# A change to a kernel

A Trainium2 kernel in raw Bass. Each change is traced through the code before it is run; then its result is given, and at the end why.

## The inputs

The reference program's inputs, by name, type and shape:

~~~text
x: float32 [8, 512, 256]
ctx_1024: float32 [8, 512, 256]
L0_attn_Wq: float32 [256, 256]
L0_attn_bq: float32 [256]
L0_attn_Wk: float32 [256, 256]
L0_attn_bk: float32 [256]
L0_attn_Wv: float32 [256, 256]
L0_attn_bv: float32 [256]
L0_attn_Wp: float32 [256, 256]
L0_attn_bp: float32 [256]
L0_xattn_W_Q: float32 [16, 256, 64]
L0_xattn_W_K: float32 [16, 256, 64]
L0_xattn_W_V: float32 [16, 256, 64]
L0_xattn_W_O: float32 [16, 64, 256]
L0_xattn_b_Q: float32 [16, 64]
L0_xattn_b_K: float32 [16, 64]
L0_xattn_b_V: float32 [16, 64]
L0_xattn_b_O: float32 [256]
L0_ffn_Wg: float32 [8, 256]
L0_ffn_W1: float32 [8, 512, 256]
L0_ffn_b1: float32 [8, 512]
L0_ffn_W2: float32 [8, 512, 256]
L0_ffn_b2: float32 [8, 512]
L0_ffn_W3: float32 [8, 256, 512]
L0_ffn_b3: float32 [8, 256]
~~~

## The kernel

This version passes the check below. Parts that the changes do not touch are left out, as marked.

~~~python
from contextlib import ExitStack
import numpy as np
import concourse.bass as bass
from concourse import mybir
F32 = mybir.dt.float32
F32R = mybir.dt.float32r
BF16 = mybir.dt.bfloat16
FP8 = mybir.dt.float8e4
U32 = mybir.dt.uint32
I32 = mybir.dt.int32
ALU = mybir.AluOpType
ACT = mybir.ActivationFunctionType
AX_X = mybir.AxisListType.X
P = 128
NB, SEQ, DIM = 8, 512, 256
TOK = NB * SEQ
TT = SEQ // P
DC = DIM // P
LIN_D = 16
HEADS, HD = 16, 64
PAIRS = HEADS // 2
INNER = HEADS * HD
UNITS = HEADS * TT
ORDER = (3, 0, 2, 1)
NE, FF, TOPK = 8, 512, 2
FC = FF // P
ROWTILES = TOK // P
MOE_TILES = TOK * TOPK // P + NE - 1
LIST_COLS = MOE_TILES + 2
HOT = 8
POOL_HOT = 5
DUMP = TOK * TOPK
GT = 2
GROUPS = ROWTILES // GT
DEPTH = 8
STORES = 4
ROWBUFS = 4
LOOK = 6
BUFS = 8
EPS = 1e-5
FAR = 1e30
C_IDENT, C_TRI, C_BLOCK, C_IOTA, C_LANE = 0, P, 2 * P, 3 * P, 4 * P
C_CODE = C_LANE + 8
C_MASK = C_CODE + ROWTILES
C_COLS = C_MASK + SEQ
# ... lines 46 to 63 left out
def unit(u):
    return u // (2 * TT), ORDER[u // 2 % TT], u % 2
def at(i, per, k):
    return i * per + k
TABLE_OWN = ([(2 * TT * p + 1, "V", p + 1) for p in range(PAIRS - 1)]
             + [(2 * TT * p + n, job, p + 2) for p in range(PAIRS - 2) for n, job in ((3, "K"), (6, "Q"))])
TABLE_TAIL = [(3, "wo", 0), (4, "wo", 1), (6, "wo", 2), (8, "wo", 3), (15, "x2T", 0), (18, "x2T", 1), (21, "gate", 0)]
TABLE_NEXT = [(12, "kv", 0), (13, "kv", 1), (19, "kv", 2), (20, "kv", 3), (23, "q", 0), (26, "q", 1), (28, "vTk", 0),
# ... lines 72 to 74 left out
    def __init__(self, i, base, norms, own=True, tail=True, ahead=True):
        self.i, self.base = i, base
        self.own, self.tail, self.ahead = own, tail, ahead
        self.tail_norm, self.ahead_norm = norms, norms + (1 if tail else 0)
        self.table = sorted(TABLE_OWN * own + TABLE_TAIL * tail + TABLE_NEXT * ahead)
    def number(self, job, k=0):
        return self.base + [(j, n) for _, j, n in self.table if j not in "KQ"].index((job, k))
    def slot(self, u):
        return [(job, k) for s, job, k in self.table if s == u]
def in_bank7(table):
    return sum(job not in "KQ" for _, job, _ in table)
PER_ROUND = in_bank7(TABLE_OWN + TABLE_TAIL + TABLE_NEXT)
BEFORE_0 = in_bank7(TABLE_NEXT) - in_bank7(TABLE_TAIL)
def kq_events(job, k):
    return 2 * k + (1 if job == "K" else 2) + (2 * PAIRS if k < 2 else 0)
def prologue():
    return Round(-1, 0, 0, own=False, tail=False)
def first_round():
    return Round(0, in_bank7(TABLE_NEXT), 1, tail=False)
def middle_round(i):
    return Round(i, i * PER_ROUND + BEFORE_0, i * 2)
def last_round():
    return Round(NB - 1, (NB - 1) * PER_ROUND + BEFORE_0, 2 * NB - 2, ahead=False)
def epilogue():
    return Round(NB, NB * PER_ROUND - in_bank7(TABLE_TAIL), 2 * NB - 1, own=False, ahead=False)
PRODUCTS = NB * PER_ROUND
PRODUCT_BANKS = (7, 3)
REST_BANKS = (4, 5, 6)
def bank_of(number):
    return PRODUCT_BANKS[number % len(PRODUCT_BANKS)]
def score_bank(r, u):
    return at(r.i + 1, UNITS, u) % 3
def decoder_kernel(nc, x, xT, cT, Wq, Wk, Wv, Wp, bq, bk, bv, bp, WQ, WK, WV, WO, bQ, bK, bV, bO,
                   WgT, W1T, b1, W2T, b2, W3T, b3, consts, out):
    x2_d = nc.dram_tensor("x2_rows", (TOK, DIM + TOPK), F32, kind="Internal").ap()
    sum_d = nc.dram_tensor("sum_rows", (TOK + P, DIM), F32, kind="Internal").ap()
    with ExitStack() as ctx:
        def sb(name, shape, dt=F32):
            return ctx.enter_context(nc.sbuf_tensor(name, shape, dt))
        def sem(name):
            return ctx.enter_context(nc.semaphore(name))
        PS = ctx.enter_context(nc.psum_tensor("PS", [P, 8, 512], F32))
# ... lines 117 to 124 left out
        ZH, ZL = (w1H[:, n * PAIRS * SEQ:(n + 1) * PAIRS * SEQ].rearrange("p (a b) -> p a b", b=SEQ) for n in range(2))
        QH, QL, KH, KL = (w2H[:, n * 2 * SEQ:(n + 1) * 2 * SEQ].rearrange("p (a b) -> p a b", b=SEQ) for n in range(4))
# ... lines 127 to 129 left out
        ARENA = 32 * 1024 + 520
        with nc.sbuf_tensor("arena", [P, ARENA], F32) as arena:
# ... lines 132 to 136 left out
        def view(stage, *shape, dt=F32):
            n = int(np.prod(shape)) * (4 if dt in (F32, F32R, U32, I32) else 2 if dt == BF16 else 1) // 4
            a = used[stage]
            used[stage] += n
            assert used[stage] <= ARENA, used
            v = arena[:, a:a + n]
            if dt != F32:
                v = v.bitcast(dt)
            if len(shape) > 1:
                names = "abc"[:len(shape)]
                v = v.rearrange(f"p ({' '.join(names)}) -> p {' '.join(names)}",
                                **dict(zip(names[1:], shape[1:])))
            return v
# ... lines 150 to 162 left out
        EARLY = used[0]
# ... lines 164 to 168 left out
        q_s = view(0, DC, SEQ)
        x2T_s = q_s
        x1_s = view(0, TT, DIM)
        stats, mv, rstd = view(0, TT, 8), view(0, TT, 2), view(0, TT)
        stats1, mv1, rstd1 = view(0, TT, 8), view(0, TT, 2), view(0, TT)
        V_s = view(0, 2, TT, P)
        prob = view(0, BUFS, SEQ)
        smin, ssum, sinv = view(0, BUFS), view(0, BUFS), view(0, BUFS)
        PT = [view(0, TT, SEQ) for _ in range(4)]
        wO_raw = PT[0].rearrange("p a b -> p (a b)").rearrange("p (a b) -> p a b", b=DIM)
        stage_w = [prob[:, n * BUFS // 2:(n + 1) * BUFS // 2].rearrange("p a b -> p (a b)") for n in range(2)]
        w1_raw, w2_raw = view(1, NE * DC * FF), view(1, NE * DC * FF)
        W2_EARLY = (EARLY - NE * DC * FF) // (DC * FF)
        xgT_space = view(1, 4 * DIM)
        w3_sb = view(1, NE * FC * DIM)
        b3_b = view(1, NE * DIM)
        mark = used[1]
        top = view(1, ROWTILES, NE)
        topi = view(1, ROWTILES, NE, dt=U32)
        choice = view(1, TOPK, ROWTILES)
        lane_hot = view(1, 2, HOT, P, dt=BF16)
        used[1] -= 2 * HOT * P // 2
        past = xgT_space[:, 0:LIST_COLS * NE].rearrange("p (t e) -> p t e", e=NE)
        onehot = view(1, TOPK, ROWTILES * NE)
        run_a, run_b = view(1, ROWTILES, NE), view(1, ROWTILES, NE)
        both_b = view(1, ROWTILES * NE, dt=BF16)
        before = view(1, ROWTILES, NE)
        etiles, etiles_i = view(1, NE), view(1, NE, dt=I32)
        cum_a, cum_b = view(1, NE), view(1, NE)
        slot = view(1, TOPK, ROWTILES)
        slot_i, tile_i, lane_i = (view(1, TOPK * ROWTILES, dt=I32) for _ in range(3))
        tile_f, lane_f = view(1, TOPK * ROWTILES), view(1, TOPK * ROWTILES)
        tile_hot, code_hot = view(1, 2, HOT, LIST_COLS), view(1, 2, HOT, 2 * LIST_COLS, dt=BF16)
        hi_s, code, empty = view(1, LIST_COLS), view(1, LIST_COLS), view(1, LIST_COLS)
        expert_f = view(1, LIST_COLS)
        expert = sb("expert", [P, LIST_COLS], I32)
        gather_l = sb("gather_l", [P, LIST_COLS], U32)
        scatter_l = sb("scatter_l", [P, LIST_COLS], U32)
        choice_hot, choice_sum = sb("choice_hot", [P, LIST_COLS, TOPK]), sb("choice_sum", [P, TOPK])
        neg_ident = sb("neg_ident", [P, P], F32R)
        slot_gate = sb("slot_gate", [P, LIST_COLS])
        code_i, entry_i, part_i = (view(1, LIST_COLS, dt=I32) for _ in range(3))
        gap, gate_a, gate_b = (view(1, ROWTILES) for _ in range(3))
        used[1] = mark
        xg = view(1, ROWBUFS, DIM + TOPK)
        b1_t, b2_t = view(1, 2, FF), view(1, 2, FF)
        g_s, v_s = view(1, 2, FF), view(1, 2, FF)
        yo = view(1, 2, DIM)
        used[1] = 0
        xx, oo = view(1, DEPTH, GT, DIM), view(1, STORES, GT, DIM)
        stats4, mv4, rstd4 = view(1, DEPTH, GT, 8), view(1, DEPTH, GT, 2), view(1, DEPTH, GT)
        s_const, s_wq, s_wlin, s_wo = sem("const_in"), sem("wq_in"), sem("lin_weights_in"), sem("wo_in")
        s_wraw = [sem(f"raw_weights_in{q}") for q in range(4)]
        s_w1, s_w2, s_w2end, s_w3 = sem("w1_in"), sem("w2_in"), sem("w2_end_in"), sem("w3_b3_in")
        s_b = [sem(f"tile_bias_in{h}") for h in range(2)]
        s_negI = sem("neg_ident")
        s_wOH, s_wOL = sem("wO_rounded"), sem("wO_rest")
        r_w1h, r_w1l, r_w2h, r_w2l = sem("w1_rounded"), sem("w1_rest"), sem("w2_rounded"), sem("w2_rest")
        s_cb, s_wexp, s_wmag, s_wadd, s_wcvt = sem("consts_bf16"), sem("w_exponents"), sem("w_magic"), sem("w_added"), sem("w_rounded")
        s_nbQ, s_wscaled = sem("scaled_bQ"), sem("scaled_WQ")
        s_xT, s_xr, s_cT, s_x2out = sem("xT_in"), sem("x_rows_in"), sem("ctx_in"), sem("x2_out")
        p7, x7 = sem("product_mm"), [sem(f"product_read{h}") for h in range(2)]
        d_z = sem("Z_rest")
        p_kq, a_h, d_l = sem("KQ_mm"), sem("KQ_rounded"), sem("KQ_rest")
        p_s, p_t, p_z = sem("score_mm"), sem("probT_mm"), sem("z_mm")
        a_k, a_e, a_t = sem("k_exp_relu"), sem("exp_done"), sem("probT0_sb")
        d_kf, d_qf, d_ce, d_cm = sem("k_feat"), sem("q_feat"), sem("ctx_exponents"), sem("ctx_magic")
        d_st, d_mv, d_x1, d_xq, d_x2 = sem("ln_stats"), sem("ln_mean_var"), sem("x1_rows"), sem("x1q_rows"), sem("x2_rows_sb")
        d_min, d_inv, d_t, a_z = sem("row_min"), sem("row_inv"), sem("probT1_sb"), sem("Z_rounded")
        g_ca, g_cq, g_res, g_ve, g_rs, g_n, g_res2 = sem("ctx_added"), sem("ctx_rounded"), sem("x_plus_bias"), sem("var_eps"), sem("rstd"), sem("prob_normed"), sem("x1_plus_bias")
        r_d, r_e, r_pre, r_hot, r_list, r_tab = sem("route_dve"), sem("route_exp"), sem("prefix_mm"), sem("hot_ready"), sem("list_mm"), sem("tables_ready")
        r_gap = sem("logit_gap")
        r_lane, r_tile, r_low, r_high = sem("lane_hot"), sem("tile_hot"), sem("code_low"), sem("code_high")
        s_sum, s_gate = sem("sum_rows_set"), sem("gates_out")
        m_in, m_out = [sem(f"tokens_in{h}") for h in range(ROWBUFS)], [sem(f"rows_out{h}") for h in range(2)]
        c_in, s_out = [sem(f"mix_in{h}") for h in range(DEPTH)], [sem(f"out_stored{h}") for h in range(STORES)]
        m_xt, m_xs, m_g, m_v, m_ht, m_o = sem("xgT_mm"), sem("xgT_sb"), sem("g_mm"), sem("v_mm"), sem("hT_mm"), sem("o_mm")
        m_pick = sem("slot_gate_picked")
        p_w2 = sem("w2_rest_mm")
        m_xh, m_gb, m_vb, m_si_, m_h, m_hs, m_yo = sem("xgT_rounded"), sem("g_bias"), sem("v_bias"), sem("silu"), sem("h_sb"), sem("hT_sb"), sem("yo_sb")
        c_st, c_mv, c_ve, c_rs, c_o = sem("mix_stats"), sem("mix_mv"), sem("mix_ve"), sem("mix_rstd"), sem("mix_out")
        s_passed = sem("waits_passed")
        def wait_alone(eng, semaphore, value):
            eng.wait_ge(semaphore, value)
            eng.sem_inc(s_passed, 1)
        def wait_past(eng, semaphore, i, per, k):
            if not (isinstance(i, int) and at(i, per, k) <= 0):
                eng.wait_ge(semaphore, at(i, per, k))
        def wait_read(eng, number):
            eng.wait_ge(x7[number % 2], number // 2 + 1)
        def tile(u, k):
            return u * 2 + k, u + k // 2, k % 2
        block = ctx.enter_context(nc.Block())
        ds = bass.ds
        N_WRAW = 12
        raw_w = [(w, wt, k, n) for w, wt in ((WK, wK), (WQ, wQ), (WV, wV)) for k in range(DC) for n in range(2)]
        @block.sync
        def _(sp):
            sp.dma_start(cst[:, :], consts).then_inc(s_const, 16)
            def load_transposed(i):
                sp.dma_start(xT_s, xT[:, ds(i * SEQ, SEQ)].rearrange("(c p) t -> p c t", p=P)).then_inc(s_xT, 16)
                sp.dma_start(cT_s, cT[:, ds(i * SEQ, SEQ)].rearrange("(c p) t -> p c t", p=P)).then_inc(s_cT, 16)
            def load_rows(i):
                sp.dma_start(xr_s, x[ds(i * SEQ, SEQ), :].rearrange("(a p) d -> p a d", p=P)).then_inc(s_xr, 16)
            sp.dma_start(wq, Wq.rearrange("(c p) n -> p c n", p=P)).then_inc(s_wq, 16)
            sp.dma_start(bq_c, bq.rearrange("(c p) -> p c", p=P), allow_slow_non_contiguous=True).then_inc(s_wq, 16)
            load_transposed(0)
            for w, dst in ((Wk, wk), (Wv, wv), (Wp, wp)):
                sp.dma_start(dst, w.rearrange("(c p) n -> p c n", p=P)).then_inc(s_wlin, 16)
            sp.dma_start(bkv_b[:, 0:DIM], bk.partition_broadcast(P)).then_inc(s_wlin, 16)
            sp.dma_start(bkv_b[:, DIM:2 * DIM], bv.partition_broadcast(P)).then_inc(s_wlin, 16)
            sp.dma_start(bp_b, bp.partition_broadcast(P)).then_inc(s_wlin, 16)
            load_rows(0)
            for n, (w, _, k, c) in enumerate(raw_w):
                if n >= 4:
                    sp.wait_ge(s_wcvt, n - 3)
                sp.dma_start(stage_w[0][:, (n % 4) * 512:(n % 4) * 512 + 512],
                             w[k * P:(k + 1) * P, c * 512:(c + 1) * 512]).then_inc(s_wraw[n % 4], 16)
            sp.dma_start(wO_raw, WO.rearrange("(c p) n -> p c n", p=P)).then_inc(s_wo, 16)
            sp.dma_start(wg, WgT.rearrange("(c p) n -> p c n", p=P)).then_inc(s_wo, 16)
            sp.dma_start(bQ_c, bQ.rearrange("(c p) -> p c", p=P), allow_slow_non_contiguous=True).then_inc(s_wo, 16)
            sp.dma_start(bK_c, bK.rearrange("(c p) -> p c", p=P), allow_slow_non_contiguous=True).then_inc(s_wo, 16)
            sp.dma_start(bV_b, bV.partition_broadcast(P)).then_inc(s_wo, 16)
            sp.dma_start(bO_b, bO.partition_broadcast(P)).then_inc(s_wo, 16)
            sp.wait_ge(s_const, 16)
            sp.dma_start(sum_d[TOK:TOK + P, :], cst[:, 0:DIM]).then_inc(s_sum, 16)
            def store_x2(i):
                sp.wait_ge(d_x2, at(i, TT, TT))
                sp.dma_start(x2_d[ds(i * SEQ, SEQ), 0:DIM].rearrange("(a p) d -> p a d", p=P), x1_s).then_inc(s_x2out, 16)
                sp.dma_start(sum_d[ds(i * SEQ, SEQ), :].rearrange("(a p) d -> p a d", p=P), x1_s).then_inc(s_x2out, 16)
            sp.wait_ge(g_cq, 1)
# ... lines 300 to 311 left out
            def load_w(dst, w, a, b, done):
                sp.dma_start(dst[:, a * DC * FF:b * DC * FF].rearrange("p (e c f) -> p e c f", e=b - a, c=DC),
                             w[a:b].rearrange("e (c p) f -> p e c f", p=P)).then_inc(done, 16)
# ... lines 315 to 335 left out
            def load_mix(i):
                a, n = i * GT * P, GT * P
                sp.dma_start(xx[:, i % DEPTH], sum_d[a:a + n, :].rearrange("(p a) d -> p a d", p=P)).then_inc(c_in[i % DEPTH], 16)
            for i in range(DEPTH):
                load_mix(i)
            for i in range(GROUPS):
                sp.wait_ge(c_o, GT * (i + 1))
                sp.dma_start(out[i * GT * P:(i + 1) * GT * P, :].rearrange("(p a) d -> p a d", p=P), oo[:, i % STORES])\
                  .then_inc(s_out[i % STORES], 16)
                if i + DEPTH < GROUPS:
                    load_mix(i + DEPTH)
            for h in range(STORES):
                sp.wait_ge(s_out[h], 16 * GROUPS // STORES)
        @block.tensor
        def _(pe):
            mm = nc.tensor.matmul
            B6 = PS[:, 6, :]
            def q_features(r, m):
                B7 = PS[:, bank_of(r.number("q", m)), :]
                pe.wait_ge(s_xT, at(r.i, 16, 32))
                for k in range(DC):
                    last = mm(B7, wq[:, k, m * P:(m + 1) * P], xT_s[:, k, :], start=k == 0, stop=k == DC - 1)
                return last
            def kv_rows(r, t):
                B7 = PS[:, bank_of(r.number("kv", t)), :]
                pe.wait_ge(s_xT, at(r.i, 16, 32))
                for n, w in enumerate((wk, wv)):
                    for k in range(DC):
                        last = mm(B7[:, n * DIM:(n + 1) * DIM], xT_s[:, k, t * P:(t + 1) * P], w[:, k, :],
                                  start=k == 0, stop=k == DC - 1)
                return last
            def vTk(r):
                B7 = PS[:, bank_of(r.number("vTk")), :]
                pe.wait_ge(d_kf, at(r.i, TT, 2 * TT))
                for g in range(DC):
                    for t in range(TT):
                        last = mm(B7[:, g * P:(g + 1) * P], kv_s[:, t, DIM + g * P:DIM + (g + 1) * P],
                                  kv_s[:, t, g * P:(g + 1) * P], start=t == 0, stop=t == TT - 1)
                return last
            def vTkWp(r):
                B7 = PS[:, bank_of(r.number("vTkWp")), :]
                wait_read(pe, r.number("vTk"))
                for g in range(DC):
                    last = mm(B7[:, g * DIM:(g + 1) * DIM], bd_s[:, g, :], wp[:, g, :], start=True, stop=True)
                return last
            def lin_rows(r, n):
                B7 = PS[:, bank_of(r.number("y", n)), :]
                pe.wait_ge(d_qf, at(r.i, DC, 2 * DC))
                wait_read(pe, r.number("vTkWp"))
                for t in (2 * n, 2 * n + 1):
                    for g in range(DC):
                        last = mm(B7[:, (t % 2) * DIM:(t % 2 + 1) * DIM], q_s[:, g, t * P:(t + 1) * P],
                                  m_s[:, g, :], start=g == 0, stop=g == DC - 1)
                return last
            def x1T(r, k):
                B7 = PS[:, bank_of(r.number("x1T", k)), :]
                wait_alone(pe, d_xq, at(r.i, TT, 2 * TT))
                for t in range(TT):
                    last = mm(B7[:, t * P:(t + 1) * P], x1q_s[:, t, k * P:(k + 1) * P], ident_b[:, :], start=True, stop=True)
                return last
            def proj_k(r, p):
                if p == 0:
                    pe.wait_ge(g_cq, at(r.i, 1, 2))
                for k in range(DC):
                    last = mm(B6, wK[:, k, p * P:(p + 1) * P], cq_s[:, k, :], start=k == 0, stop=k == DC - 1)
                return last
            def proj_q(r, p):
                if p == 0:
                    wait_read(pe, r.number("x1T", 1))
                for k in range(DC):
                    last = mm(B6, wQ[:, k, p * P:(p + 1) * P], x1qT_s[:, k, :], start=k == 0, stop=k == DC - 1)
                return last
            def proj_v(r, p):
                B7 = PS[:, bank_of(r.number("V", p)), :]
                for t in range(TT):
                    for k in range(DC):
                        last = mm(B7[:, t * P:(t + 1) * P], cq_s[:, k, t * P:(t + 1) * P], wV[:, k, p * P:(p + 1) * P],
                                  start=k == 0, stop=k == DC - 1)
                return last
# ... lines 415 to 423 left out
            def x2T(r, k):
                B7 = PS[:, bank_of(r.number("x2T", k)), :]
                pe.wait_ge(d_x2, at(r.i, TT, 0))
                for t in range(TT):
                    last = nc.tensor.transpose(B7[:, t * P:(t + 1) * P], x1_s[:, t, k * P:(k + 1) * P], ident)
                return last
            def gate(r):
                B7 = PS[:, bank_of(r.number("gate")), :]
                wait_read(pe, r.number("x2T", DC - 1))
                for t in range(TT):
                    for k in range(DC):
                        last = mm(B7[:, t * NE:(t + 1) * NE], x2T_s[:, k, t * P:(t + 1) * P], wg[:, k, :],
                                  start=k == 0, stop=k == DC - 1)
                return last
# ... lines 438 to 480 left out
            def transposes(r, u):
                p, t, e = unit(u)
                pe.wait_ge(g_n, at(r.i, UNITS, u + 1))
                wait_past(pe, (a_t, d_t)[e], r.i, UNITS // 2, u // 2)
                for j in range(t + 1):
                    last = nc.tensor.transpose(PS[:, 4 + e, j * P:(j + 1) * P], prob[:, u % BUFS, j * P:(j + 1) * P], ident)
                last.then_inc(p_t, 1)
# ... lines 488 to 566 left out
            def expert_of(s):
                return pe.value_load(expert[0:1, s:s + 1], min_val=0, max_val=NE - 1)
            def tokensT(s, nth, h):
                pe.wait_ge(m_in[s % ROWBUFS], 16 * (s // ROWBUFS + 1))
                for k in range(DC):
                    last = nc.tensor.transpose(PS[:, 0, k * P:(k + 1) * P], xg[:, s % ROWBUFS, k * P:(k + 1) * P], ident)
                last.then_inc(m_xt, 1)
            def up(e, h, bank, w_high, w_low, done):
                wH, wL = (w[:, ds(e * (DC * FF), DC * FF)] for w in (w_high, w_low))
                for k in range(DC):
                    for n, (x_part, w_part) in enumerate(((xgTH, wH), (xgTH, wL), (xgTL, wH))):
                        last = mm(PS[:, bank + h, :], x_part[:, h, k * P:(k + 1) * P], w_part[:, k * FF:(k + 1) * FF],
                                  start=k == 0 and n == 0, stop=k == DC - 1 and n == 2)
                last.then_inc(done, 1)
            def up_g(e, s, nth, h):
                pe.wait_ge(m_xs, at(s, 1, 1))
                up(e, h, 1, w1H, w1L, m_g)
            def up_v(e, s, nth, h):
                up(e, h, 3, w2H, w2L, m_v)
            def hiddenT(s, nth, h):
                pe.wait_ge(m_h, at(s, 1, 1))
                for f in range(FC):
                    last = nc.tensor.transpose(PS[:, 5, f * P:(f + 1) * P], v_s[:, h, f * P:(f + 1) * P], ident)
                last.then_inc(m_ht, 1)
            def down(e, s, nth, h, bank_read, value):
                pe.wait_ge(bank_read, value)
                pe.wait_ge(m_hs, at(s, 1, 1))
                w_e = w3_sb[:, ds(e * (FC * DIM), FC * DIM)]
                for f in range(FC):
                    last = mm(PS[:, 6, 0:DIM], hT[:, f * P:(f + 1) * P], w_e[:, f * DIM:(f + 1) * DIM],
                              start=f == 0, stop=f == FC - 1)
                last.then_inc(m_o, 1)
# ... lines 599 to 624 left out
        def _(act):
            A = nc.scalar.activation
            B6 = PS[:, 6, :]
            def read(r, job, k):
                if job not in ("K", "Q", "x1T", "x2T", "q", "vTkWp"):
                    return
                if job == "q" and k > 0:
                    act.wait_ge(d_qf, at(r.i, DC, DC + k))
                if job in ("K", "Q"):
                    high, bias = (KH, bK_c) if job == "K" else (QH, nbQ)
                    act.wait_ge(p_kq, at(r.i, 2 * PAIRS, kq_events(job, k)))
                    A(high[:, k % 2, :], B6, ACT.Identity, bias=bias[:, k:k + 1]).then_inc(a_h, 1)
                    return
                act.wait_ge(p7, r.number(job, k) + 1)
                B7 = PS[:, bank_of(r.number(job, k)), :]
                if job == "x1T":
# ... lines 641 to 645 left out
                else:
                    A(q_s[:, k, :], B7, ACT.Exp, bias=bq_c[:, k:k + 1])
                    A(rq_s, B7, ACT.Relu, bias=bq_c[:, k:k + 1]).then_inc(x7[r.number(job, k) % 2], 1)
            def k_exp_relu(r, t):
                wait_read(act, r.number("kv", t))
                wait_past(act, d_kf, r.i, TT, TT + t)
                A(ek_s, kv_s[:, t, 0:DIM], ACT.Exp)
                A(rk_s, kv_s[:, t, 0:DIM], ACT.Relu).then_inc(a_k, 1)
            def exps(r, u):
                n = (unit(u)[1] + 1) * P
                act.wait_ge(d_min, at(r.i, UNITS, u + 1))
                b = u % BUFS
                A(prob[:, b, 0:n], prob[:, b, 0:n], ACT.Exp, bias=smin[:, b:b + 1], scale=-1.0,
                  accum_out=ssum[:, b:b + 1]).then_inc(a_e, 1)
            def z_rows(r, p):
                act.wait_ge(p_z, at(r.i, PAIRS, p + 1))
                if p == 0 and r.tail:
                    act.wait_ge(p7, r.number("wo", TT - 1) + 1)
                A(ZH[:, p % PAIRS, :], B6, ACT.Copy).then_inc(a_z, 1)
            def run(r):
                for u in range(UNITS):
# ... lines 667 to 671 left out
                    if e == 0:
                        act.wait_ge(p_t, at(r.i, UNITS, u + 1))
                        A(PT[2 * (p % 2)][:, 0:t + 1, t * P:(t + 1) * P],
                          PS[:, 4, 0:(t + 1) * P].rearrange("p (a b) -> p a b", b=P), ACT.Copy).then_inc(a_t, 1)
                    if u + LOOK < UNITS or r.ahead:
                        exps(r, u + LOOK)
                    for job, k in r.slot(u - 2):
                        if job == "kv":
                            k_exp_relu(r, k)
            act.wait_ge(s_wq, 16 * 2)
            for _, job, k in prologue().table:
                if (job, k) == ("K", 0):
                    act.wait_ge(s_wo, 16 * 6)
                    A(wOH, wO_raw, ACT.Copy).then_inc(s_wOH, 1)
                    A(nbQ, bQ_c, ACT.Copy, scale=-1.0 / HD ** 0.5).then_inc(s_nbQ, 1)
                    act.wait_ge(s_nbQ, 1)
                read(prologue(), job, k)
                if job == "kv":
# ... lines 690 to 697 left out
            def round_w1(e):
                part = slice(e * DC * FF, (e + 1) * DC * FF)
                A(w1H[:, part], w1_raw[:, part], ACT.Copy).then_inc(r_w1h, 1)
            def round_w2(e):
                part = slice(e * DC * FF, (e + 1) * DC * FF)
                A(w2H[:, part], w2_raw[:, part], ACT.Copy).then_inc(r_w2h, 1)
            def rest_w2(e):
                for half in (2 * e, 2 * e + 1):
                    act.wait_ge(p_w2, half + 1)
                    A(w2L[:, half * FF:(half + 1) * FF], PS[:, REST_BANKS[half % 3], :], ACT.Copy).then_inc(r_w2l, 1)
            act.wait_ge(s_w2, 16)
            for e in range(NE // 2):
                round_w2(e)
            act.wait_ge(s_w1, 16)
            act.wait_ge(p7, epilogue().number("wo", TT - 1) + 1)
            for e in range(NE // 2):
                round_w1(e)
            rest_w2(0)
            for _, job, k in epilogue().table:
                read(epilogue(), job, k)
            rest_w2(1)
            round_w2(NE // 2)
            act.wait_ge(r_gap, 1)
            A(gates[:, :, 1], gap, ACT.Exp).then_inc(r_e, 1)
            for e in range(NE // 2 + 1, W2_EARLY):
                round_w2(e)
            act.wait_ge(s_w2end, 16)
            for e in range(W2_EARLY, NE):
                round_w2(e)
            rest_w2(2)
            round_w1(4)
            round_w1(5)
            rest_w2(3)
            round_w1(6)
            rest_w2(4)
            round_w1(7)
            rest_w2(5)
            for c in range(ROWTILES * TOPK // HOT):
                low = C_LANE + 2 + c * HOT // ROWTILES
                if c >= 2:
                    act.wait_ge(r_list, c - 1)
                act.wait_ge(r_tile, c + 1)
                for m in range(POOL_HOT, HOT):
                    A(code_hot[:, c % 2, m, LIST_COLS:], tile_hot[:, c % 2, m], ACT.Copy, scale=float((c * HOT + m) % ROWTILES))
                A(code_hot[:, c % 2, :, 0:LIST_COLS], tile_hot[:, c % 2], ACT.Copy, scale=cst[:, low:low + 1]).then_inc(r_low, 1)
            for e in range(6, NE):
                rest_w2(e)
            def tokens_high(s, nth, h):
                act.wait_ge(m_xt, at(s, 1, 1))
                A(xgTH[:, h, :], PS[:, 0, 0:DIM], ACT.Copy).then_inc(m_xh, 1)
            def silu(s, nth, h):
                act.wait_ge(m_gb, at(s, 1, 1))
                A(g_s[:, h, :], g_s[:, h, :], ACT.Silu).then_inc(m_si_, 1)
            def hidden(s, nth, h):
                act.wait_ge(m_ht, at(s, 1, 1))
                A(hT[:, :], PS[:, 5, :], ACT.Copy).then_inc(m_hs, 1)
            tokens_high(*tile(0, 0))
            tokens_high(*tile(0, 1))
            silu(*tile(0, 0))
            for n in range(1, MOE_TILES):
                hidden(*tile(0, n - 1))
                if n + 1 < MOE_TILES:
                    tokens_high(*tile(0, n + 1))
                silu(*tile(0, n))
            hidden(*tile(0, MOE_TILES - 1))
        @block.vector
        def _(ve):
            V = nc.vector
            def row_stats(t, pre, st, pre_done, value, done_st):
                ve.wait_ge(pre_done, value)
                V.bn_stats(st[:, t, 0:6], pre[:, t, :]).then_inc(done_st, 1)
            def mean_var(t, st, mvt, done_st, value, done_mv):
                wait_alone(ve, done_st, value)
                V.bn_aggr(mvt[:, t, :], st[:, t, 0:6]).then_inc(done_mv, 1)
            B6 = PS[:, 6, :]
            def read(r, job, k):
                if job not in ("K", "Q", "V", "wo", "gate", "kv", "vTk", "y"):
                    return
                if job in ("K", "Q"):
                    high, low, bias = (KH, KL, bK_c) if job == "K" else (QH, QL, nbQ)
                    ve.wait_ge(a_h, at(r.i, 2 * PAIRS, kq_events(job, k)))
                    V.scalar_tensor_tensor(low[:, k % 2, :], B6, bias[:, k:k + 1], high[:, k % 2, :].bitcast(F32),
                                           ALU.add, ALU.subtract).then_inc(d_l, 1)
                    return
                if job == "wo":
                    ve.wait_ge(g_res2, at(r.i, 1, 0))
                if job == "y":
                    ve.wait_ge(g_res, at(r.i, 1, 2))
                ve.wait_ge(p7, r.number(job, k) + 1)
                B7 = PS[:, bank_of(r.number(job, k)), :]
                if job == "V":
                    V.tensor_tensor(V_s[:, k % 2], B7.rearrange("p (a b) -> p a b", b=P),
                                    bV_b[:, k * P:(k + 1) * P].unsqueeze(1).to_broadcast([P, TT, P]), ALU.add).then_inc(x7[r.number(job, k) % 2], 1)
                elif job == "wo":
                    V.tensor_tensor(x1_s[:, k, :], B7[:, 0:DIM], x1_s[:, k, :], ALU.add).then_inc(x7[r.number(job, k) % 2], 1)
                elif job == "gate":
                    V.tensor_copy(logits[:, ds(r.i * TT - TT, TT), :], B7[:, 0:TT * NE].rearrange("p (a b) -> p a b", b=NE))\
                     .then_inc(x7[r.number(job, k) % 2], 1)
                elif job == "kv":
                    V.tensor_tensor(kv_s[:, k, :], B7, bkv_b, ALU.add).then_inc(x7[r.number(job, k) % 2], 1)
                elif job == "vTk":
                    V.tensor_tensor(bd_s, B7[:, 0:DIM].rearrange("p (a b) -> p a b", b=P),
                                    cst[:, C_BLOCK:C_BLOCK + P].unsqueeze(1).to_broadcast([P, DC, P]), ALU.mult).then_inc(x7[r.number(job, k) % 2], 1)
                else:
                    V.tensor_tensor(xr_s[:, 2 * k:2 * k + 2, :], B7.rearrange("p (a b) -> p a b", b=DIM),
                                    xr_s[:, 2 * k:2 * k + 2, :], ALU.add).then_inc(x7[r.number(job, k) % 2], 1)
            def q_feature(r, m):
                wait_read(ve, r.number("q", m))
                V.scalar_tensor_tensor(q_s[:, m, :], q_s[:, m, :], 1.0, rq_s, ALU.min, ALU.add).then_inc(d_qf, 1)
            def k_feature(r, t):
                ve.wait_ge(a_k, at(r.i, TT, TT + t + 1))
                V.scalar_tensor_tensor(kv_s[:, t, 0:DIM], ek_s, 1.0, rk_s, ALU.min, ALU.add).then_inc(d_kf, 1)
            def context_magic(r):
                ve.wait_ge(s_cT, at(r.i, 16, 32))
                wait_past(ve, g_cq, r.i, 1, 1)
                V.tensor_scalar(qm_s.bitcast(U32), cT_s.bitcast(U32), 0x7F800000, None, ALU.bitwise_and).then_inc(d_ce, 1)
                ve.wait_ge(d_ce, at(r.i, 1, 2))
                V.tensor_scalar(qm_s, qm_s, 2.0 ** -6, 1.5 * 2.0 ** 20, ALU.max, ALU.mult).then_inc(d_cm, 1)
            def lin_stats(r, t):
                row_stats(t, xr_s, stats1, x7[r.number("y", t // 2) % 2], r.number("y", t // 2) // 2 + 1, d_st)
            def lin_mean_var(r):
                for t in range(TT):
                    mean_var(t, stats1, mv1, d_st, at(r.ahead_norm, TT, t + 1), d_mv)
            def x1q_rows(r, half):
                if half == 0:
                    wait_alone(ve, g_rs, at(r.ahead_norm, 1, 1))
                for t in (2 * half, 2 * half + 1):
                    V.tensor_scalar(x1q_s[:, t, :], xr_s[:, t, :], mv1[:, t, 0:1], rstd1[:, t:t + 1], ALU.subtract, ALU.mult,
                                    saturate=False).then_inc(d_xq, 1)
            def out_stats(r, t):
                row_stats(t, x1_s, stats, x7[r.number("wo", t) % 2], r.number("wo", t) // 2 + 1, d_st)
            def out_mean_var(r):
                for t in range(TT):
                    mean_var(t, stats, mv, d_st, at(r.tail_norm, TT, t + 1), d_mv)
            def x2_rows(r, half):
                if half == 0:
                    ve.wait_ge(g_rs, at(r.tail_norm, 1, 1))
                for t in (2 * half, 2 * half + 1):
                    V.tensor_scalar(x1_s[:, t, :], x1_s[:, t, :], mv[:, t, 0:1], rstd[:, t:t + 1], ALU.subtract, ALU.mult)\
                     .then_inc(d_x2, 1)
            def x1_rows(r, half):
                if r.tail and half == 0:
                    wait_alone(ve, s_x2out, at(r.i, 32, 0))
                for t in (2 * half, 2 * half + 1):
                    V.tensor_scalar(x1_s[:, t, :], xr_s[:, t, :], mv1[:, t, 0:1], rstd1[:, t:t + 1], ALU.subtract, ALU.mult)\
                     .then_inc(d_x1, 1)
            def row_min(r, u):
                n = (unit(u)[1] + 1) * P
                ve.wait_ge(p_s, at(r.i, UNITS, u + 1))
                b = u % BUFS
                wait_past(ve, p_t, r.i, UNITS, u - BUFS + 1)
                V.tensor_tensor_reduce(prob[:, b, 0:n], PS[:, score_bank(r, u), 0:n], cst[:, C_MASK + SEQ - n:C_MASK + SEQ], 1.0, 3.0 * FAR,
                                       ALU.add, ALU.min, smin[:, b:b + 1]).then_inc(d_min, 1)
            def row_inv(r, u):
                ve.wait_ge(a_e, at(r.i, UNITS, u + 1))
                V.reciprocal(sinv[:, u % BUFS:u % BUFS + 1], ssum[:, u % BUFS:u % BUFS + 1]).then_inc(d_inv, 1)
            def z_rest(r, p):
                ve.wait_ge(a_z, at(r.i, PAIRS, p + 1))
                V.tensor_tensor(ZL[:, p % PAIRS, :], B6, ZH[:, p % PAIRS, :].bitcast(F32), ALU.subtract).then_inc(d_z, 1)
            def run(r):
                for u in range(UNITS):
# ... lines 859 to 901 left out
            V.tensor_copy(tri_b[:, :], cst[:, C_TRI:C_TRI + P]).then_inc(s_cb, 1)
            V.tensor_scalar(neg_ident[:, :], ident, -1.0, None, ALU.mult).then_inc(s_negI, 1)
            raw_bits, magic = stage_w[0], stage_w[1]
            def round_weights(n):
# ... lines 906 to 911 left out
                ve.wait_ge(s_wexp, n + 1)
                V.tensor_scalar(magic[:, m + 512:m + 1024], magic[:, m:m + 512], 2.0 ** -6, 1.5 * 2.0 ** 20, ALU.max, ALU.mult)\
                 .then_inc(s_wmag, 1)
                ve.wait_ge(s_wmag, n + 1)
                V.tensor_tensor(magic[:, m:m + 512], raw_bits[:, q:q + 512], magic[:, m + 512:m + 1024], ALU.add).then_inc(s_wadd, 1)
                ve.wait_ge(s_wadd, n + 1)
                V.tensor_tensor(wt[:, k, c * 512:(c + 1) * 512], magic[:, m:m + 512], magic[:, m + 512:m + 1024], ALU.subtract)\
                 .then_inc(s_wcvt, 1)
            ve.wait_ge(s_wlin, 16 * 6)
# ... lines 921 to 923 left out
            for n, (_, job, k) in enumerate(r.table):
                if (job, k) == ("K", 0):
                    ve.wait_ge(s_wo, 16 * 6)
                    ve.wait_ge(s_wOH, 1)
                    V.tensor_tensor(wOL, wO_raw, wOH.bitcast(F32), ALU.subtract).then_inc(s_wOL, 1)
                elif (job, k) == ("Q", 0):
                    ve.wait_ge(s_nbQ, 1)
# ... lines 931 to 946 left out
                if n + 1 == 2 * N_WRAW // 3:
                    ve.wait_ge(s_wcvt, n + 1)
                    V.tensor_scalar(wQ, wQ, -1.0 / HD ** 0.5, None, ALU.mult).then_inc(s_wscaled, 1)
            for u in range(LOOK):
                row_min(r, UNITS + u)
# ... lines 952 to 958 left out
            def done(ins):
                ins.then_inc(r_d, 1)
                step[0] += 1
                ve.wait_ge(r_d, step[0])
            def best_two(a, b):
                for t in range(a, b):
                    last = V.max(top[:, t, :], logits[:, t, :])
                done(last)
                for t in range(a, b):
                    last = V.max_index(topi[:, t, :], top[:, t, :], logits[:, t, :])
                done(last)
            def w1_rest(e):
                part = slice(e * DC * FF, (e + 1) * DC * FF)
                ve.wait_ge(r_w1h, e + 1)
                V.tensor_tensor(w1L[:, part], w1_raw[:, part], w1H[:, part].bitcast(F32), ALU.subtract).then_inc(r_w1l, 1)
            r = epilogue()
            z_rest(r, -1)
# ... lines 976 to 990 left out
            best_two(ROWTILES - TT, ROWTILES)
            V.tensor_tensor(gap, top[:, :, 1], top[:, :, 0], ALU.subtract).then_inc(r_gap, 1)
            done(V.tensor_copy(choice, topi[:, :, 0:TOPK].rearrange("p t j -> p j t")))
            iota_e = cst[:, C_IOTA:C_IOTA + NE].unsqueeze(1).to_broadcast([P, ROWTILES, NE])
# ... lines 995 to 1005 left out
            while d < ROWTILES:
# ... lines 1007 to 1009 left out
                d *= 2
            done(V.tensor_tensor(gate_a, gates[:, :, 1], gate_b, ALU.mult))
            done(V.tensor_copy(gates[:, :, 0], gate_b))
            V.tensor_copy(gates[:, :, 1], gate_a).then_inc(r_e, 1)
# ... lines 1014 to 1020 left out
            while d < NE:
# ... lines 1022 to 1024 left out
                d *= 2
            done(V.tensor_tensor(cb, ca, etiles, ALU.subtract))
            done(V.tensor_scalar(cb, cb, float(P), None, ALU.mult))
            done(V.tensor_tensor(before, a, PS[:, 1, 0:ROWTILES * NE].rearrange("p (t e) -> p t e", e=NE), ALU.subtract))
            done(V.tensor_tensor(before, before, PS[:, 0, 0:ROWTILES * NE].rearrange("p (t e) -> p t e", e=NE), ALU.add))
            done(V.tensor_tensor(before, before, cb.unsqueeze(1).to_broadcast([P, ROWTILES, NE]), ALU.add))
            for j in range(TOPK):
                done(V.tensor_tensor(hot[j], hot[j], before, ALU.mult))
                done(V.tensor_reduce(slot[:, j, :], hot[j], AX_X, ALU.add))
            flat = slot.rearrange("p j t -> p (j t)")
# ... lines 1035 to 1053 left out
            done(V.tensor_copy(hi_s, PS[:, 2, LIST_COLS:2 * LIST_COLS]))
            done(V.scalar_tensor_tensor(code, hi_s, float(TOPK * P), PS[:, 2, 0:LIST_COLS], ALU.mult, ALU.add))
            done(V.tensor_scalar(empty, code, 0.0, cst[:, C_LANE + 1:C_LANE + 2], ALU.is_equal, ALU.mult))
            done(V.tensor_scalar(hi_s, code, -1.0, 0.0, ALU.add, ALU.max))
            done(V.tensor_tensor(empty, empty, code, ALU.add))
# ... lines 1059 to 1064 left out
            done(V.tensor_copy(choice_hot[:, :, 1], part_i))
            done(V.tensor_scalar(choice_hot[:, :, 0], choice_hot[:, :, 1], -1.0, 1.0, ALU.mult, ALU.add))
            for e in range(NE // 2, NE):
                w1_rest(e)
            def expert_of(s):
                return ve.value_load(expert[0:1, ds(s, 1)], min_val=0, max_val=NE - 1)
            def pick_gate(s, nth, h):
                ve.wait_ge(m_in[s % ROWBUFS], 16 * (s // ROWBUFS + 1))
                V.tensor_tensor_reduce(choice_sum[:, :], xg[:, s % ROWBUFS, DIM:DIM + TOPK], choice_hot[:, s, :], 1.0, 0.0,
                                       ALU.mult, ALU.add, slot_gate[:, s:s + 1]).then_inc(m_pick, 1)
            def tokens_rest(s, nth, h):
                ve.wait_ge(m_xh, at(s, 1, 1))
                V.tensor_tensor(xgTL[:, h, :], PS[:, 0, 0:DIM], xgTH[:, h, :].bitcast(F32), ALU.subtract).then_inc(m_xs, 1)
            def gate_bias(s, nth, h):
                ve.wait_ge(s_b[h], at(nth, 32, 32))
                ve.wait_ge(m_g, at(s, 1, 1))
                V.tensor_tensor(g_s[:, h, :], PS[:, 1 + h, :], b1_t[:, h, :], ALU.add).then_inc(m_gb, 1)
            def gated(s, nth, h):
                ve.wait_ge(m_v, at(s, 1, 1))
                V.tensor_tensor(v_s[:, h, :], PS[:, 3 + h, :], b2_t[:, h, :], ALU.add).then_inc(m_vb, 1)
                ve.wait_ge(m_si_, at(s, 1, 1))
                ve.wait_ge(m_vb, at(s, 1, 1))
                ve.wait_ge(m_pick, at(s, 1, 1))
                V.scalar_tensor_tensor(v_s[:, h, :], g_s[:, h, :], slot_gate[:, ds(s, 1)], v_s[:, h, :], ALU.mult, ALU.mult).then_inc(m_h, 1)
            def rows_out(s, nth, h, wait=True):
                e = expert_of(s)
                ve.wait_ge(m_o, at(s, 1, 1))
                if wait:
                    ve.wait_ge(m_out[h], nth * 16)
                V.scalar_tensor_tensor(yo[:, h, :], b3_b[:, ds(e * DIM, DIM)], slot_gate[:, ds(s, 1)], PS[:, 6, 0:DIM], ALU.mult, ALU.add)\
                 .then_inc(m_yo, 1)
            ve.wait_ge(s_w3, 16 * 2)
            pick_gate(*tile(0, 0))
            tokens_rest(*tile(0, 0))
            gate_bias(*tile(0, 0))
            pick_gate(*tile(0, 1))
            tokens_rest(*tile(0, 1))
            gated(*tile(0, 0))
            for n in range(1, MOE_TILES):
                gate_bias(*tile(0, n))
                if n + 1 < MOE_TILES:
                    pick_gate(*tile(0, n + 1))
                    tokens_rest(*tile(0, n + 1))
                gated(*tile(0, n))
                rows_out(*tile(0, n - 1), wait=n > 2)
            rows_out(*tile(0, MOE_TILES - 1))
            def mix(i):
                h = i % DEPTH
                for t in range(GT):
                    row_stats(t, xx[:, h], stats4[:, h], c_in[h], 16 * (i // DEPTH + 1), c_st)
                for t in range(GT):
                    mean_var(t, stats4[:, h], mv4[:, h], c_st, i * GT + t + 1, c_mv)
            mix(0)
            mix(1)
            for i in range(GROUPS):
                h = i % DEPTH
                if i + 2 < GROUPS:
                    mix(i + 2)
                ve.wait_ge(c_rs, i + 1)
                if i >= STORES:
                    ve.wait_ge(s_out[i % STORES], 16 * (i // STORES))
                for t in range(GT):
                    V.tensor_scalar(oo[:, i % STORES, t, :], xx[:, h, t, :], mv4[:, h, t, 0:1], rstd4[:, h, t:t + 1], ALU.subtract, ALU.mult)\
                     .then_inc(c_o, 1)
        @block.gpsimd
        def _(po):
            G = nc.gpsimd
            half = cst[:, C_LANE + 4:C_LANE + 8]
            def rsqrt(out_, mvt, ve_sem, n, done):
                G.tensor_scalar(out_, mvt[:, :, 1], EPS, 1.0, ALU.add, ALU.mult).then_inc(ve_sem, 1)
                wait_alone(po, ve_sem, n)
                G.tensor_tensor(out_, out_, half[:, 0:mvt.shape[1]], ALU.pow).then_inc(done, 1)
            po.wait_ge(s_const, 16)
            po.wait_ge(s_wlin, 16 * 6)
            def signal(last, piece, semaphore):
                if piece == TT - 1:
                    last.then_inc(semaphore, 1)
            def quarter(v, n):
                half = SEQ * DC // TT
                return v[:, n * half // SEQ, n * half % SEQ:n * half % SEQ + half]
            def x_plus_bias(r, n):
                if n == 0:
                    po.wait_ge(s_xr, at(r.i, 16, 32))
                signal(G.tensor_tensor(xr_s[:, n, :], xr_s[:, n, :], bp_b, ALU.add), n, g_res)
            def context_add(r, n):
                if n == 0:
                    po.wait_ge(d_cm, at(r.i, 1, 2))
                signal(G.tensor_tensor(quarter(cT_s, n), quarter(cT_s, n), quarter(qm_s, n), ALU.add), n, g_ca)
            def context_subtract(r, n):
                if n == 0:
                    po.wait_ge(g_ca, at(r.i, 1, 2))
                    if r.own:
                        po.wait_ge(p7, r.number("V", PAIRS - 1) + 1)
                signal(G.tensor_tensor(quarter(cq_s, n), quarter(cT_s, n), quarter(qm_s, n), ALU.subtract), n, g_cq)
            def x1_plus_bias(r, n):
                if n == 0:
                    if not r.tail:
                        po.wait_ge(s_wo, 16 * 6)
                    po.wait_ge(d_x1, at(r.i, TT, TT))
                signal(G.tensor_tensor(x1_s[:, n, :], x1_s[:, n, :], bO_b, ALU.add), n, g_res2)
            def lin_rstd(r):
                wait_alone(po, d_mv, at(r.ahead_norm, TT, TT))
                rsqrt(rstd1, mv1, g_ve, at(r.ahead_norm, 1, 1), g_rs)
            def out_rstd(r):
                wait_alone(po, d_mv, at(r.tail_norm, TT, TT))
                rsqrt(rstd, mv, g_ve, at(r.tail_norm, 1, 1), g_rs)
            def run(r):
                for u in range(UNITS):
                    n = (unit(u)[1] + 1) * P
                    wait_alone(po, d_inv, at(r.i, UNITS, u + 1))
                    b = u % BUFS
                    G.tensor_scalar(prob[:, b, 0:n], prob[:, b, 0:n], sinv[:, b:b + 1], 1.0, ALU.mult, ALU.mult).then_inc(g_n, 1)
                    if r.tail and u == 14:
                        out_rstd(r)
# ... lines 1179 to 1188 left out
                        context_subtract(r, 2 * u - 103)
            for n in range(TT):
                x_plus_bias(prologue(), n)
            for n in range(TT):
                context_add(prologue(), n)
            lin_rstd(prologue())
            for n in range(TT):
                context_subtract(prologue(), n)
            run(first_round())
            for i in range(1, NB - 1):
                run(middle_round(i))
            run(last_round())
            out_rstd(epilogue())
            def gather(s, nth, h):
                G.indirect_dma_start(out=xg[:, s % ROWBUFS, :], out_offset=None, in_=x2_d,
                                     in_offset=bass.IndirectOffsetOnAxis(ap=gather_l[:, s:s + 1], axis=0)).then_inc(m_in[s % ROWBUFS], 16)
            def scatter(s, nth, h):
                if s >= 1:
                    po.wait_ge(m_out[1 - h], 16 * (nth + h))
                po.wait_ge(m_yo, s + 1)
                G.indirect_dma_start(out=sum_d, out_offset=bass.IndirectOffsetOnAxis(ap=scatter_l[:, s:s + 1], axis=0),
                                     in_=yo[:, h, :], in_offset=None, compute_op=ALU.add).then_inc(m_out[h], 16)
            def row_buffer_free(s, nth, h):
                po.wait_ge(m_xt, s + 1)
                po.wait_ge(m_pick, s + 1)
            for c in range(ROWTILES * TOPK // HOT):
                first = C_CODE + c * HOT % ROWTILES
                if c >= 2:
                    po.wait_ge(r_list, c - 1)
                po.wait_ge(r_tile, c + 1)
                G.tensor_tensor(code_hot[:, c % 2, 0:POOL_HOT, LIST_COLS:], tile_hot[:, c % 2, 0:POOL_HOT],
                                cst[:, first:first + POOL_HOT].unsqueeze(2).to_broadcast([P, POOL_HOT, LIST_COLS]),
                                ALU.mult).then_inc(r_high, 1)
            po.wait_ge(r_tab, 1)
            po.wait_ge(s_x2out, 32 * NB)
            po.wait_ge(s_sum, 16)
            po.wait_ge(s_gate, 16)
            for n in range(ROWBUFS):
                gather(*tile(0, n))
            row_buffer_free(*tile(0, 0))
            gather(*tile(0, ROWBUFS))
            for n in range(1, MOE_TILES):
                if n + ROWBUFS < MOE_TILES:
                    row_buffer_free(*tile(0, n))
                    gather(*tile(0, n + ROWBUFS))
                scatter(*tile(0, n - 1))
            scatter(*tile(0, MOE_TILES - 1))
            for i in range(GROUPS):
                po.wait_ge(c_mv, GT * (i + 1))
                rsqrt(rstd4[:, i % DEPTH], mv4[:, i % DEPTH], c_ve, i + 1, c_rs)
_IN = ["x", "xT", "cT", "Wq", "Wk", "Wv", "Wp", "bq", "bk", "bv", "bp", "WQ", "WK", "WV", "WO", "bQ", "bK", "bV", "bO",
       "WgT", "W1T", "b1", "W2T", "b2", "W3T", "b3", "consts"]
def kernel(x, ctx_1024, L0_attn_Wq, L0_attn_bq, L0_attn_Wk, L0_attn_bk, L0_attn_Wv, L0_attn_bv, L0_attn_Wp, L0_attn_bp,
           L0_xattn_W_Q, L0_xattn_W_K, L0_xattn_W_V, L0_xattn_W_O, L0_xattn_b_Q, L0_xattn_b_K, L0_xattn_b_V, L0_xattn_b_O,
           L0_ffn_Wg, L0_ffn_W1, L0_ffn_b1, L0_ffn_W2, L0_ffn_b2, L0_ffn_W3, L0_ffn_b3):
    import concourse.bacc as bacc
    from concourse.bass_utils import run_bass_kernel_spmd
    x = np.asarray(x)
    ctx_1024 = np.asarray(ctx_1024)
    def cols(w):
        return np.asarray(w).transpose(1, 0, 2).reshape(DIM, INNER)
    arrays = dict(
        x=x.reshape(TOK, DIM), xT=x.reshape(TOK, DIM).T, cT=ctx_1024.reshape(TOK, DIM).T,
        Wq=L0_attn_Wq, Wk=L0_attn_Wk, Wv=L0_attn_Wv, Wp=L0_attn_Wp, bq=L0_attn_bq, bk=L0_attn_bk, bv=L0_attn_bv, bp=L0_attn_bp,
        WQ=cols(L0_xattn_W_Q), WK=cols(L0_xattn_W_K), WV=cols(L0_xattn_W_V), WO=np.asarray(L0_xattn_W_O).reshape(INNER, DIM),
        bQ=np.asarray(L0_xattn_b_Q).reshape(INNER), bK=np.asarray(L0_xattn_b_K).reshape(INNER),
        bV=np.asarray(L0_xattn_b_V).reshape(INNER), bO=L0_xattn_b_O,
        WgT=np.asarray(L0_ffn_Wg).T, W1T=np.asarray(L0_ffn_W1).transpose(0, 2, 1), b1=np.asarray(L0_ffn_b1).reshape(-1),
        W2T=np.asarray(L0_ffn_W2).transpose(0, 2, 1), b2=np.asarray(L0_ffn_b2).reshape(-1),
        W3T=np.asarray(L0_ffn_W3).transpose(0, 2, 1), b3=np.asarray(L0_ffn_b3).reshape(-1), consts=constants())
    arrays = {n: np.ascontiguousarray(arrays[n]) for n in _IN}
    nc = bacc.Bacc("TRN2", target_bir_lowering=False, num_devices=1)
    args = {n: nc.dram_tensor(f"in_{n}", a.shape, mybir.dt.from_np(a.dtype), kind="ExternalInput").ap() for n, a in arrays.items()}
    out = nc.dram_tensor("out_rows", (TOK, DIM), F32, kind="ExternalOutput").ap()
    decoder_kernel(nc, out=out, **args)
    r = run_bass_kernel_spmd(nc, [{f"in_{n}": a for n, a in arrays.items()}], core_ids=[0])
    return r.results[0]["out_rows"].reshape(x.shape)
~~~

## The check

Each version is built for the chip and then run in the instruction-level simulator with its race detector on. The run must end, and the outputs must be finite and agree with the reference within bounds. A version can fail by a data race, a semaphore race, a deadlock, NaN or inf, wrong values, a read of memory that it has not written, or a refusal by the build. The simulator fills memory that was never written with NaN and refuses most reads of bytes that still belong to an earlier tile.

## Change 1, to the kernel above

~~~diff
--- before.py
+++ after.py
@@ -216,7 +216,7 @@
         yo = view(1, 2, DIM)
         used[1] = 0
         xx, oo = view(1, DEPTH, GT, DIM), view(1, STORES, GT, DIM)
-        stats4, mv4, rstd4 = view(1, DEPTH, GT, 8), view(1, DEPTH, GT, 2), view(1, DEPTH, GT)
+        stats4, mv4, rstd4, shift4 = view(1, DEPTH, GT, 8), view(1, DEPTH, GT, 2), view(1, DEPTH, GT), view(1, DEPTH, GT)
         s_const, s_wq, s_wlin, s_wo = sem("const_in"), sem("wq_in"), sem("lin_weights_in"), sem("wo_in")
         s_wraw = [sem(f"raw_weights_in{q}") for q in range(4)]
         s_w1, s_w2, s_w2end, s_w3 = sem("w1_in"), sem("w2_in"), sem("w2_end_in"), sem("w3_b3_in")
@@ -246,7 +246,7 @@
         m_pick = sem("slot_gate_picked")
         p_w2 = sem("w2_rest_mm")
         m_xh, m_gb, m_vb, m_si_, m_h, m_hs, m_yo = sem("xgT_rounded"), sem("g_bias"), sem("v_bias"), sem("silu"), sem("h_sb"), sem("hT_sb"), sem("yo_sb")
-        c_st, c_mv, c_ve, c_rs, c_o = sem("mix_stats"), sem("mix_mv"), sem("mix_ve"), sem("mix_rstd"), sem("mix_out")
+        c_sh, c_st, c_mv, c_ve, c_rs, c_o = sem("mix_shift"), sem("mix_stats"), sem("mix_mv"), sem("mix_ve"), sem("mix_rstd"), sem("mix_out")
         s_passed = sem("waits_passed")
         def wait_alone(eng, semaphore, value):
             eng.wait_ge(semaphore, value)
@@ -760,6 +760,13 @@
                     tokens_high(*tile(0, n + 1))
                 silu(*tile(0, n))
             hidden(*tile(0, MOE_TILES - 1))
+            for i in range(GROUPS):
+                act.wait_ge(c_sh, i + 1)
+                if i >= STORES:
+                    act.wait_ge(s_out[i % STORES], 16 * (i // STORES))
+                for t in range(GT):
+                    A(oo[:, i % STORES, t, :], xx[:, i % DEPTH, t, :], ACT.Identity, bias=shift4[:, i % DEPTH, t:t + 1],
+                      scale=rstd4[:, i % DEPTH, t:t + 1]).then_inc(c_o, 1)
         @block.vector
         def _(ve):
             V = nc.vector
@@ -1117,15 +1124,11 @@
             mix(0)
             mix(1)
             for i in range(GROUPS):
-                h = i % DEPTH
                 if i + 2 < GROUPS:
                     mix(i + 2)
                 ve.wait_ge(c_rs, i + 1)
-                if i >= STORES:
-                    ve.wait_ge(s_out[i % STORES], 16 * (i // STORES))
-                for t in range(GT):
-                    V.tensor_scalar(oo[:, i % STORES, t, :], xx[:, h, t, :], mv4[:, h, t, 0:1], rstd4[:, h, t:t + 1], ALU.subtract, ALU.mult)\
-                     .then_inc(c_o, 1)
+                V.scalar_tensor_tensor(shift4[:, i % DEPTH], mv4[:, i % DEPTH, :, 0], -1.0, rstd4[:, i % DEPTH], ALU.mult, ALU.mult)\
+                 .then_inc(c_sh, 1)
         @block.gpsimd
         def _(po):
             G = nc.gpsimd
~~~

### Trace

1. The hunks in order.
   - Views: `shift4 = view(1, DEPTH, GT)` is added after `rstd4`.
   - Semaphores: `c_sh` is added.
   - ScalarE: after the last `hidden`, a loop of `GROUPS` trips waits on `c_sh` and `s_out`. It reads `xx`, `shift4` and `rstd4`, writes `oo` and increments `c_o`.
   - VectorE: `h`, the `s_out` wait and the two `tensor_scalar` writes of `oo` go. One `scalar_tensor_tensor` per group writes `shift4` and increments `c_sh`.

2. Space. After `used[1] = 0` the words are `xx` 8·2·256 = 4096, `oo` 4·2·256 = 2048, `stats4` 128, `mv4` 32, `rstd4` 16 and `shift4` 16. The end is 6336, against `ARENA` = 33288. `shift4` takes words 6320 to 6335. Semaphores number about 117 with the new one, and the Trainium skill gives 256 per core. Both fit.

3. Does anything still use words 6320 to 6335 when `shift4` is first written? They lie in `w1_raw` (8192 words from 0), in expert 6's part (6144 to 7167). The printed readers of `w1_raw` there are `round_w1(6)` on ScalarE and `w1_rest(6)` on VectorE, which waits `ve.wait_ge(r_w1h, e + 1)`, that is 7. Both come before VectorE's expert loop, and the `shift4` write comes after it, so ScalarE's read is ordered by `r_w1h` and VectorE's own read lies far back behind waited work. The lines that make SP wait before the first `load_mix` are left out, but this change does not move them.

4. Legality of the VectorE instruction. `shift4[:, i % DEPTH]` is [128, 2]. `mv4[:, i % DEPTH, :, 0]` is [128, 2] with step 2, and `rstd4[:, i % DEPTH]` is [128, 2]. The argument order (out, in0, scalar, in1, op0, op1) agrees with `q_feature`. The value is (mean · -1) · rstd. Both inputs are fp32 SBUF starting at partition 0, so the quadrant hazard between two SBUF inputs does not arise.

5. Legality of the ScalarE instruction. ACTIVATE computes func(scale·in + bias), and the Trainium skill, on ScalarE's activation LUTs, allows scale and bias as [128,1] per-partition pointers. `shift4[:, s, t:t+1]` and `rstd4[:, s, t:t+1]` are [128, 1]; `xx[:, s, t, :]` and `oo[:, b, t, :]` are [128, 256]. Identity is already used with a pointer bias in `read`. The result is rstd·x - mean·rstd, the same as (x - mean)·rstd but for fp32 rounding.

6. Are `mv4` and `rstd4` complete when VectorE reads them? For group 0, `mix(0)` raises `c_mv` to 2. Pool waits `c_mv` ≥ 2, and its `rsqrt` writes `rstd4` with `c_ve` = 1 in between, then raises `c_rs` to 1. VectorE waits `c_rs` ≥ 1. That chain also covers VectorE's own read after write of `mv4`, which the DRAIN alone would not make safe. For group 15 the values are `c_mv` 32 and `c_rs` 16. Every input is waited for.

7. Does ScalarE see `xx`, although it has no `c_in` wait? `row_stats` on VectorE waits `c_in[h]` ≥ 16·(i//8 + 1) before the statistics of group i. `c_mv`, Pool, `c_rs`, the shift and `c_sh` then follow, and ScalarE waits `c_sh` ≥ i + 1. For group 9 that is `c_in[1]` ≥ 32, then `c_sh` ≥ 10. Each slot has one load in flight, because the next waits for `c_o`. The same chain covers `rstd4`, written by Pool.

8. Reuse of `xx`. SP issues `load_mix(i + 8)` after `c_o` ≥ 2(i + 1). `c_o` now rises only on ScalarE, twice per group, attached to the activations that read `xx`. The statistics reads on VectorE precede `c_sh`, hence those activations. So at i = 0, `c_o` = 2 proves both engines finished with slot 0, and at i = 7, `c_o` = 16 does so for slot 7. No reader is left uncovered.

9. Reuse of the small buffers, the riskiest place, since VectorE and Pool now overwrite slots that ScalarE reads. Could VectorE write `shift4` for group 8 before ScalarE finishes group 0? VectorE reaches `mix(8)` at loop index 6, where it waits `c_in[0]` ≥ 32. That load is issued only after `c_o` ≥ 2, after both ScalarE reads of group 0. The shift for group 8 follows later on the same queue. Pool's rewrite of `rstd4` slot 0 waits `c_mv` ≥ 18, which comes after that same `mix(8)`. For the last group, 15, the needed load waits `c_o` ≥ 16, after group 7. The distance of 8 holds throughout.

10. Reuse of `oo`. The removed wait on VectorE is replaced by `act.wait_ge(s_out[i % STORES], 16 * (i // STORES))`. Group 4 waits `s_out[0]` ≥ 16, group 15 waits `s_out[3]` ≥ 48. The store of group i + 4 cannot be issued before ScalarE has passed that wait and raised `c_o`, so only one store per semaphore is in flight and no other increment can fill the count. SP's final wait is 16·16//4 = 64, four stores per slot. VectorE touches `oo` no more, so it needs no wait. First writes to `oo` over `w1_raw` follow `c_sh`, after VectorE's old reads, and ScalarE's own reads are ordered through `r_w1h` and VectorE.

11. Can the new chain close a cycle? ScalarE enters its loop after `hidden` of the last tile, which waits for `m_ht`; no expert step waits for `c_o` or `c_sh`. VectorE's two `mix` groups and index i need only `c_in` for group i + 2. For i + 2 = 8 that load needs `c_o` = 2, produced by ScalarE from `c_sh` = 1, which VectorE issued at index 0. For group 15, at index 13, it needs group 7's output, whose shift came at index 7. ScalarE at group 4 needs store 0, which SP issues after `c_o` = 2. No circular wait appears.

12. Leftover names: the deleted `h` is used nowhere else in that loop, and each new line spells out `i % DEPTH`. `c_sh` has one producer, with 16 increments, and `c_o` reaches 32, SP's last wait.

13. Weighing. No fault was found in space, operands, ordering, counts or arithmetic. The riskiest new access is the overwrite of `shift4` and `rstd4` while ScalarE may read them, closed by SP's `sp.wait_ge(c_o, GT * (i + 1))` ahead of `load_mix(i + DEPTH)` and the `c_in` wait in `mix`. The forecast is that the version passes.

Verdict before the run: it passes the check (chance of passing: 93 in 100).

### Result

The version passed the check. It also gave the right result on a Trainium2 chip.

## Why change 1 passed

A near version was refused by the build:

~~~text
ValueError: I-27769: Engine Pool is invalid for TensorScalarPtr instruction. Must be DVE. A scalar_tensor_tensor runs only on the Vector engine (DVE), and the compiler refuses the program. Use nc.vector.scalar_tensor_tensor
  line 1265, in kernel: decoder_kernel(nc, out=out, **args)
  line 1128, in decoder_kernel: @block.gpsimd
  line 1239, in _: G.scalar_tensor_tensor(shift4[:, i % DEPTH], mv4[:, i % DEPTH, :, 0], -1.0, rstd4[:, i % DEPTH], ALU.mult, ALU.mult)\
~~~

From that version to this one:

~~~diff
--- before.py
+++ after.py
@@ -1122,8 +1122,12 @@
                 for t in range(GT):
                     mean_var(t, stats4[:, h], mv4[:, h], c_st, i * GT + t + 1, c_mv)
+            mix(0)
+            mix(1)
             for i in range(GROUPS):
-                if i >= DEPTH:
-                    ve.wait_ge(c_o, GT * (i - DEPTH + 1))
-                mix(i)
+                if i + 2 < GROUPS:
+                    mix(i + 2)
+                ve.wait_ge(c_rs, i + 1)
+                V.scalar_tensor_tensor(shift4[:, i % DEPTH], mv4[:, i % DEPTH, :, 0], -1.0, rstd4[:, i % DEPTH], ALU.mult, ALU.mult)\
+                 .then_inc(c_sh, 1)
         @block.gpsimd
         def _(po):
@@ -1236,7 +1240,4 @@
                 po.wait_ge(c_mv, GT * (i + 1))
                 rsqrt(rstd4[:, i % DEPTH], mv4[:, i % DEPTH], c_ve, i + 1, c_rs)
-                po.wait_ge(c_rs, i + 1)
-                G.scalar_tensor_tensor(shift4[:, i % DEPTH], mv4[:, i % DEPTH, :, 0], -1.0, rstd4[:, i % DEPTH], ALU.mult, ALU.mult)\
-                 .then_inc(c_sh, 1)
 _IN = ["x", "xT", "cT", "Wq", "Wk", "Wv", "Wp", "bq", "bk", "bv", "bp", "WQ", "WK", "WV", "WO", "bQ", "bK", "bV", "bO",
        "WgT", "W1T", "b1", "W2T", "b2", "W3T", "b3", "consts"]
~~~

The rule shown by a run concerns the engine of the shift. The near version issued `G.scalar_tensor_tensor(shift4[:, i % DEPTH], ...)` on Pool, and the build answered "Engine Pool is invalid for TensorScalarPtr instruction. Must be DVE." The rule comes from that message. The passing version issues the same operands as `V.scalar_tensor_tensor(...)`, so the refusal is gone.

The move brings an order to keep. Pool writes `rstd4`, and VectorE now reads it, so `ve.wait_ge(c_rs, i + 1)` must precede the shift. Pool itself waits on `c_mv`, so the wait also covers VectorE's read of `mv4`. Running `mix(i + 2)` ahead keeps VectorE supplied while Pool works.

Slot reuse is closed elsewhere. SP issues `load_mix(i + DEPTH)` only after `sp.wait_ge(c_o, GT * (i + 1))`, and `c_o` now rises on the ScalarE activations that read `xx`, `shift4` and `rstd4`. `mix(8)` waits for that load through `c_in[0]` ≥ 32, so VectorE and Pool rewrite slot 0 after ScalarE's two reads of group 0. The near version's separate `ve.wait_ge(c_o, GT * (i - DEPTH + 1))` could therefore go. A version without SP's wait was not run.

The trace in hindsight. The forecast was right. Step 4 settles operand legality on VectorE, the point that the near version's refusal bears on, though it does not say that Pool would be refused. Step 6 closes the read of `rstd4`, step 9 the reuse of `shift4` and `rstd4`, and step 10 the reuse of `oo`.

Step 2 has a false count: "about 117" semaphores; the printed creations come to 118, still under 256. Its 6336 words and the later counts (`c_mv` 18 and 32, `s_out` 48 and 64, `c_o` 32) recount correctly.

Step 3 takes `w1_raw` to start at word 0, which rests on the left-out setup of `used`, and it leaves the waits before the first `load_mix` unseen. The pass and the chip run agree with its conclusion.

Step 11 says that index i on VectorE needs only `c_in`. It also waits for `c_rs` ≥ i + 1, which Pool raises from the `c_mv` of `mix(i)`, already issued by then, so no cycle arises and its conclusion stands.

To carry over. When a normalising step moves from one engine to another, check that each instruction form is accepted on its new engine (the build accepts `scalar_tensor_tensor` only on the Vector engine). Then check that the semaphore gating the next load is raised by the last reader of the slot, or by work ordered after that reader.
